# A change to a kernel

A Trainium2 kernel in raw Bass. Each change is traced through the code before it is run; then its result is given, and at the end why.

## The inputs

The reference program's inputs, by name, type and shape:

~~~text
x: float32 [6250, 256]
src: int32 [100000]
dst: int32 [100000]
edge_weight: float32 [100000]
L0_gnn_W_l: float32 [256, 256]
L0_gnn_b_l: float32 [256]
L0_gnn_W_r: float32 [256, 256]
L0_gnn_b_r: float32 [256]
L0_gnn_att: float32 [8, 32]
L0_gnn_bias: float32 [256]
L0_ffn_Wg: float32 [256, 8]
L0_ffn_bg: float32 [8]
L0_ffn_W1: float32 [8, 256, 512]
L0_ffn_b1: float32 [8, 512]
L0_ffn_W2: float32 [8, 512, 256]
L0_ffn_b2: float32 [8, 256]
~~~

## The kernel

This version passes the check below. Parts that the changes do not touch are left out, as marked.

~~~python
from contextlib import ExitStack
import concourse.bass as bass
from concourse import mybir
F32 = mybir.dt.float32
BF16 = mybir.dt.bfloat16
I32 = mybir.dt.int32
U32 = mybir.dt.uint32
ALU = mybir.AluOpType
ACT = mybir.ActivationFunctionType
AX = mybir.AxisListType
P = 128
N, D = 6250, 256
E = 100000
H, C = 8, 32
EXPERTS, HID = 8, 512
KD = D // P
KH = HID // P
SLOPE = 0.2
EPS = 1e-5
NT = 50
NODE_TILES = -(-N // P)
ET = -(-E // P)
EPAD = ET * P
ITEMS = -(-(ET + NODE_TILES - 1) // 64) * 64
QI = -(-ITEMS // P)
BLOCKS = P // H
U = ITEMS // BLOCKS
SCAN = U * P
PAD_DST = NODE_TILES * P - 1
# ... lines 30 to 35 stand in the diff
    def __call__(self, ins, constant=None):
        self.n += 1
        ins.then_inc(self.sem, 1)
        if constant is not None:
            goal = self.eng.to_reg(self.base + self.n)
            self.eng.wait_ge(constant, 1)
            self.eng.wait_ge(self.sem, goal)
            return
        self.eng.wait_ge(self.sem, self.base + self.n)
UN = 4
class Step:
# ... lines 47 to 49 left out
    def ahead(self, by):
        return Step(self.i, self.c + by)
    def slot(self, ring):
        return self.c % ring
    def turn(self, ring):
        return self.i * (UN // ring) + self.c // ring
def wait(eng, sem, value):
    if not (isinstance(value, int) and value <= 0):
        eng.wait_ge(sem, value)
def pipeline(eng, steps, stages):
    most, least = max(a for a, _ in stages), min(a for a, _ in stages)
    def at(i, c):
        for by, stage in stages:
            g = Step(i, c + by)
            if not isinstance(i, int) or 0 <= g.n < steps:
                stage(g)
    turns = (steps - max(most, 0)) // UN
    for c in range(-most, UN):
        at(0, c)
    with eng.Fori(1, turns) as i:
        for c in range(UN):
            at(i, c)
    for c in range(turns * UN, steps - least):
        at(0, c)
def build(nc, x, src, dst, edge_weight, W_l, b_l, W_r, b_r, att, bias, Wg, bg, W1, b1, W2, b2, out):
    with ExitStack() as whole:
        def keep(name, shape, dt=F32):
            return whole.enter_context(nc.sbuf_tensor(name, shape, dt))
        def dram(name, shape, dt=F32):
            return nc.dram_tensor(name, shape, dt, kind="Internal").ap()
        d = dict(
            src=dram("src_tiles", (ET, P), I32), dst=dram("dst_tiles", (ET, P), I32),
            weight=dram("weight_tiles", (ET, P)),
            key=dram("item_keys", (1 + QI * P * P, 1)),
            log_weight=dram("item_log_weights", (QI * P, P)), breaks=dram("item_breaks", (QI * P * P, 1), BF16),
# ... lines 85 to 91 stand in the diff
            iota=keep("iota_row", [P, P]), ones=keep("ones_row", [1, P]),
            X=keep("X", [P, NT, D]),
            slot_of=keep("slot_of", [P, NT, 2], I32), tile_expert=keep("tile_expert", [1, P], I32),
        )
        constants(nc, s)
        with ExitStack() as graph:
            def held(name, shape, dt=F32):
                s[name] = graph.enter_context(nc.sbuf_tensor(name, shape, dt))
            held("jrow", [1, QI * P], I32)
# ... lines 101 to 106 stand in the diff
                s["srcs"] = scope.enter_context(nc.sbuf_tensor("item_src", [P, QI * P], I32))
                schedule(nc, d, s, x, src, dst, edge_weight, W_l, b_l, W_r, b_r, bias)
                s["right"] = scope.enter_context(nc.sbuf_tensor("right_rows", [P, NT, 3, D], BF16))
                project(nc, d, s, W_l, b_l, W_r, b_r, bias)
                scores(nc, d, s, att)
            segment_softmax(nc, d, s)
            held("acc", [P, NT, D + H])
            aggregate(nc, d, s)
            with nc.sbuf_tensor("w1", [P, EXPERTS, KD, HID], F32) as s["w1"], \
                    nc.sbuf_tensor("b1_column", [P, EXPERTS, KH], F32) as s["b1"]:
                route(nc, s, Wg, bg, W1, b1)
                with nc.sbuf_tensor("w2", [P, EXPERTS, KH, D], F32) as s["w2"]:
# ... lines 119 to 121 left out
def constants(nc, s):
    set_, ramp = nc.alloc_semaphore("const_set"), nc.alloc_semaphore("const_ramp")
    with nc.Block() as block:
        @block.gpsimd
        def _(pool):
            nc.gpsimd.memset(s["ident"][:, :], 0.0).then_inc(set_, 1)
            nc.gpsimd.memset(s["identb"][:, :], 0.0).then_inc(set_, 1)
            nc.gpsimd.memset(s["ones"][:, :], 1.0)
            nc.gpsimd.iota(s["iota"][:, :], [[1, P]], base=0, channel_multiplier=0,
                           allow_small_or_imprecise_dtypes=True).then_inc(ramp, 1)
            pool.wait_ge(set_, 2)
            for m in ("ident", "identb"):
                nc.gpsimd.affine_select(out=s[m][:, :], in_=s[m][:, :], compare_op=ALU.not_equal, fill=1.0,
                                        base=0, pattern=[[-1, P]], channel_multiplier=1).then_inc(ramp, 1)
            pool.wait_ge(ramp, 3)
def schedule(nc, d, s, x, src, dst, edge_weight, W_l, b_l, W_r, b_r, bias):
    sem = nc.alloc_semaphore
# ... lines 139 to 146 left out
    stored, row_in, dve, numbered = sem("stored"), sem("row_in"), sem("dve_schedule"), sem("numbered")
    with ExitStack() as scope:
        def sb(name, shape, dt=F32):
            return scope.enter_context(nc.sbuf_tensor(name, shape, dt))
# ... lines 151 to 166 left out
        t_idx, j_idx, base = sb("t_idx", [P, QI], I32), sb("j_idx", [P, QI], I32), sb("base", [P, QI])
# ... lines 168 to 177 left out
        with nc.Block() as block:
            @block.gpsimd
            def _(pool):
                nc.gpsimd.memset(s["X"][:, N // P:NT, :], 0.0).then_inc(cleared, 1)
# ... lines 182 to 186 left out
                nc.gpsimd.iota(number[:, :], [[P, QI]], base=0, channel_multiplier=1,
                               allow_small_or_imprecise_dtypes=True).then_inc(numbered, 1)
                pool.wait_ge(items_done, 1)
                pool.wait_ge(padded, 16 * 6)
                for q in range(QI):
                    for i, (rows, table) in enumerate(((rows_d, "dst"), (rows_s, "src"), (rows_w, "weight"))):
                        nc.gpsimd.indirect_dma_start(
                            out=rows[:, q, :], out_offset=None, in_=d[table][:, :],
                            in_offset=bass.IndirectOffsetOnAxis(ap=t_idx[:, q:q + 1], axis=0),
                        ).then_inc(gathered[i], 16)
            @block.sync
            def _(sp):
# ... lines 199 to 205 left out
                sp.dma_start(d["key"][0:1, :], pad_k[:, :]).then_inc(stored, 16)
# ... lines 207 to 212 left out
                sp.dma_start(d["node_tile"].rearrange("(q p) o -> p (q o)", p=P), j_idx[:, :],
                             allow_slow_non_contiguous=True).then_inc(stored, 16)
                sp.wait_ge(local_done, 2)
                sp.dma_start(d["key"][1:1 + QI * P * P, :].rearrange("(q p e) o -> p q (e o)", p=P, q=QI),
                             key[:, :, :]).then_inc(stored, 16)
                sp.wait_ge(stored, 16 * 3)
# ... lines 219 to 223 left out
                sp.dma_start(d["log_weight"].rearrange("(q p) e -> p q e", p=P), rows_w[:, :, :]).then_inc(stored, 16)
                sp.wait_ge(breaks_done, 1)
                sp.dma_start(d["breaks"].rearrange("(q p e) o -> p q (e o)", p=P, q=QI), breaks[:, :, :]).then_inc(stored, 16)
                sp.wait_ge(stored, 16 * 5)
                sp.wait_ge(row_in, 16)
            @block.tensor
            def _(pe):
                pe.wait_ge(ends_done, 1)
                for a in range(2):
                    for b in range(2):
                        last = nc.tensor.matmul(ps[:, 2 * a + b, 0:half], s["ones"][0:1, :],
                                                offs[0:1, a, b * half:(b + 1) * half], start=True, stop=True)
                last.then_inc(spread, 1)
                for i in range(2 * QI):
                    pe.wait_ge(local_done, 1 if i < QI else 3)
                    if i >= 2:
                        pe.wait_ge(turned_copied, i - 1)
                    from_ = local if i < QI else sf
                    nc.tensor.transpose(pt[:, i % 2, 0:P], from_[:, i % QI, :], s["ident"][:, :]).then_inc(turned, 1)
            @block.scalar
            def _(act):
                full = N // P
                act.wait_ge(padded, 16 * 6)
                act.dma_start(s["X"][:, 0:full, :], x[0:full * P, :].rearrange("(t p) f -> p t f", p=P)).then_inc(s["x_in"], 16)
                act.wait_ge(cleared, 1)
                act.dma_start(s["X"][0:N - full * P, full, :], x[full * P:N, :]).then_inc(s["x_in"], 16)
# ... lines 250 to 255 left out
                for i in range(2 * QI):
                    act.wait_ge(turned, i + 1)
                    to = (s["dl"] if i < QI else s["srcs"])[:, (i % QI) * P:(i % QI + 1) * P]
                    nc.scalar.activation(to, pt[:, i % 2, 0:P], ACT.Copy).then_inc(turned_copied, 1)
# ... lines 260 to 262 left out
            def _(v):
# ... lines 264 to 280 left out
                v.wait_ge(numbered, 1)
# ... lines 282 to 291 left out
                nc.vector.tensor_scalar(j_idx[:, :], jt[:, :], float(NT - 1), None, ALU.min).then_inc(items_done, 1)
# ... lines 293 to 299 left out
                for q in range(QI):
                    last = nc.vector.tensor_scalar(local[:, q, :], df[:, q, :], base[:, q:q + 1], None, ALU.subtract)
                last.then_inc(local_done, 1)
                v.wait_ge(local_done, 1)
                step(nc.vector.tensor_scalar(live[:, :, :], local[:, :, :], 0.0, None, ALU.is_ge))
                step(nc.vector.scalar_tensor_tensor(live[:, :, :], local[:, :, :], float(P), live[:, :, :],
                                                    ALU.is_lt, ALU.mult))
                step(nc.vector.scalar_tensor_tensor(key[:, :, :], df[:, :, :], 1.0, live[:, :, :],
                                                    ALU.add, ALU.mult))
# ... lines 309 to 318 left out
                nc.vector.scalar_tensor_tensor(rows_w[:, :, :], no_weight[:, :, :], -BIG, rows_w[:, :, :],
                                               ALU.mult, ALU.add).then_inc(weights_done, 1)
                v.wait_ge(keys_back, 16)
                step(nc.vector.tensor_tensor(live[:, :, :], with_last[:, :, :], key[:, :, :], ALU.not_equal))
                nc.vector.tensor_scalar(breaks[:, :, :], live[:, :, :], -BIG, None, ALU.mult).then_inc(breaks_done, 1)
# ... lines 324 to 330 left out
def project(nc, d, s, W_l, b_l, W_r, b_r, bias):
    sem = nc.alloc_semaphore
    w_in = s["p_w_in"]
    zero_set, zeroed = sem("zero_set"), sem("zeroed")
# ... lines 335 to 337 left out
    stored = [sem(f"left_stored{i}") for i in range(4)]
    with ExitStack() as scope:
        def sb(name, shape, dt=F32):
            return scope.enter_context(nc.sbuf_tensor(name, shape, dt))
        X = s["X"]
        W, bb, mv, std = s["W"], s["bb"], s["mv"], s["std"]
# ... lines 344 to 350 stand in the diff
        def row(g):
            return X[:, bass.ds(g.n, 1), :].rearrange("p a f -> p (a f)")
        def part(g, c):
            return s["right"][:, bass.ds(g.n, 1), c, :].rearrange("p a f -> p (a f)")
# ... lines 355 to 361 stand in the diff
                    nc.gpsimd.tensor_tensor(row(g), row(g), bb[:, 2 * D:3 * D], ALU.add).then_inc(residual, 1)
# ... lines 363 to 372 stand in the diff
                    clear(g.n)
                pipeline(sp, NT, [(0, store)])
                for t in range(NT, SLOT_TILES // 2):
                    clear(t)
                sp.wait_ge(zeroed, 16 * (SLOT_TILES // 2))
                for k in range(4):
                    sp.wait_ge(stored[k], 16 * len(range(k, NT, 4)))
            @block.vector
            def _(v):
                v.wait_ge(w_in, 80)
                def norm(g):
                    wait(v, turned, g.n - 1)
                    nc.vector.tensor_scalar(xn[:, g.slot(2), :], row(g), mv[:, bass.ds(g.n, 1), 0],
                                            std[:, 2, bass.ds(g.n, 1)], ALU.subtract, ALU.mult).then_inc(normed, 1)
                def add_biases(g):
                    wait(v, projected, g.n + 1)
                    wait(v, stored[g.slot(4)], g.turn(4) * 16)
# ... lines 390 to 403 left out
                pipeline(v, NT, [(2, norm), (0, add_biases), (-1, take_high), (-2, take_middle)])
# ... lines 405 to 421 left out
            def _(pe):
                pe.wait_ge(w_in, 80)
                def turn(g):
                    wait(pe, normed, g.n + 1)
                    wait(pe, turned_copied, g.n - 1)
                    for h in range(KD):
                        last = nc.tensor.transpose(pt[:, g.slot(2), h * P:(h + 1) * P],
                                                   xn[:, g.slot(2), h * P:(h + 1) * P], s["ident"][:, :])
                    last.then_inc(turned, 1)
# ... lines 431 to 438 left out
G = 4
RING = 4
# ... lines 441 to 444 left out
def scores(nc, d, s, att):
    sem = nc.alloc_semaphore
    att_in, att_set = sem("att_in"), sem("att_set")
    listed = sem("listed")
# ... lines 449 to 453 left out
    with ExitStack() as scope:
        def sb(name, shape, dt=F32):
            return scope.enter_context(nc.sbuf_tensor(name, shape, dt))
        def pb(name, shape, dt=F32):
            return scope.enter_context(nc.psum_tensor(name, shape, dt))
        idx = sb("idx", [P, RING, G], I32)
        rows = sb("rows", [P, RING, G, D])
        hots = sb("hots", [P, 2, G, P], BF16)
        hotT = sb("hotT", [P, 2, G, P], BF16)
        S = sb("S", [P, G * D])
# ... lines 464 to 470 left out
        with nc.Block() as block:
            @block.gpsimd
            def _(pool):
                nc.gpsimd.memset(attm[:, :, :], 0.0).then_inc(att_set, 1)
                def gather(g):
                    r = g.slot(RING)
                    goals = ((listed, g.n + 1),
                             (spilled[r], g.turn(RING) * 16),
                             (summed, g.n - (RING - 1)))
                    goals = [(m, v if isinstance(v, int) else pool.to_reg(v)) for m, v in goals]
# ... lines 481 to 483 left out
                    for n in range(G):
                        nc.gpsimd.indirect_dma_start(
                            out=rows[:, r, n, :], out_offset=None, in_=d["left"][:, :],
                            in_offset=bass.IndirectOffsetOnAxis(ap=idx[:, r, n:n + 1], axis=0),
# ... lines 488 to 490 left out
            def _(sp):
                sp.wait_ge(att_set, 1)
                for h in range(H):
                    at = h * C
# ... lines 495 to 497 left out
                def spill(g):
                    r = g.slot(RING)
                    wait(sp, gathered[r], (g.turn(RING) + 1) * (16 * G))
                    sp.dma_start(d["rows"][bass.ds(g.n, 1), :, :].rearrange("a p f -> (a p) f"),
                                 rows[:, r, :, :].rearrange("p g f -> p (g f)")).then_inc(spilled[r], 16)
# ... lines 503 to 506 left out
            def _(v):
# ... lines 508 to 514 left out
                def add_and_leak(g):
                    r = g.slot(RING)
                    wait(v, spread, g.n + 1)
                    wait(v, gathered[r], (g.turn(RING) + 1) * (16 * G))
# ... lines 519 to 524 left out
                    nc.vector.scalar_tensor_tensor(L[:, g.slot(2), :], S[:, :], SLOPE, S[:, :],
                                                   ALU.mult, ALU.max).then_inc(leaked, 1)
                def list_sources(g):
                    r = g.slot(RING)
                    wait(v, gathered[r], g.turn(RING) * (16 * G))
                    nc.vector.tensor_copy(idx[:, r, :], s["srcs"][:, bass.ds(g.n * G, G)]).then_inc(listed, 1)
# ... lines 531 to 548 left out
            def _(pe):
# ... lines 550 to 557 left out
                def spread_rows(g):
# ... lines 559 to 575 left out
                def score(g):
                    wait(pe, turned_copied, g.n + 1)
                    wait(pe, kept, g.n)
                    for n in range(G):
                        for h in range(KD):
                            at = (n * KD + h) * P
# ... lines 582 to 586 left out
def segment_softmax(nc, d, s):
    sem = nc.alloc_semaphore
# ... lines 589 to 595 left out
    with ExitStack() as scope:
        def sb(name, shape, dt=F32):
            return scope.enter_context(nc.sbuf_tensor(name, shape, dt))
        A = sb("m_A", [P, SCAN])
        R = sb("m_R", [P, SCAN + 1])
# ... lines 601 to 603 left out
        rows = sb("m_rows", [1, 8, P])
# ... lines 605 to 607 left out
        with nc.sbuf_tensor("m_breaks", [BLOCKS, SCAN + 1], BF16) as breaks:
# ... lines 609 to 617 left out
        with nc.Block() as block:
            @block.sync
            def _(sp):
                sp.dma_start(breaks[:, 0:SCAN], d["breaks"][0:BLOCKS * SCAN, :]
                             .rearrange("(b e) o -> b (e o)", b=BLOCKS)).then_inc(inputs_in, 16)
                sp.dma_start(breaks[:, SCAN:SCAN + 1], d["breaks"][SCAN:SCAN + (BLOCKS - 1) * SCAN + 1, :][::SCAN, :],
                             allow_slow_non_contiguous=True).then_inc(inputs_in, 16)
                for h in range(H):
                    sp.dma_start(M[h * BLOCKS:(h + 1) * BLOCKS, :], d["log_weight"][0:ITEMS, :]
                                 .rearrange("(b u) e -> b (u e)", b=BLOCKS)).then_inc(logs_in, 16)
                for i, at in enumerate((1, SCAN)):
                    sp.dma_start(end_keys[:, i:i + 1, :].rearrange("a i b -> a (i b)"),
                                 d["key"][at:at + (BLOCKS - 1) * SCAN + 1, :][::SCAN, :].rearrange("b o -> o b"),
                                 allow_slow_non_contiguous=True).then_inc(ends_in, 16)
            @block.vector
            def _(v):
                step = Chain(v, dve)
                nc.vector.tensor_copy(to_heads[:, :].rearrange("p (h b) -> p h b", h=H),
                                      s["identb"][0:BLOCKS, 0:BLOCKS].unsqueeze(1)
                                      .to_broadcast([BLOCKS, H, BLOCKS])).then_inc(spreads, 1)
                def flatten(g):
                    wait(v, turned, g.n - 1)
                    nc.vector.tensor_copy(flat[:, g.slot(2), :].rearrange("p (u h b) -> p u h b", u=BY, h=H),
                                          by_block[:, bass.ds(g.n * BY, BY), :, :]).then_inc(flattened, 1)
# ... lines 642 to 662 left out
                def pass_on(onward):
                    to, from_ = slice(1, BLOCKS), slice(0, BLOCKS - 1)
                    if not onward:
                        to, from_ = from_, to
# ... lines 667 to 671 left out
                    nc.vector.tensor_scalar(rows[:, 3, :], rows[:, 3, :], -BIG, None, ALU.max).then_inc(to_col, 1)
# ... lines 673 to 700 left out
            def _(act):
                def copy_breaks(g):
                    wait(act, turned, g.n + 1)
                    nc.scalar.activation(of_turn(R, g), pb[:, g.slot(2), :], ACT.Copy).then_inc(breaks_copied, 1)
                pipeline(act, turns, [(0, copy_breaks)])
                nc.scalar.preload_act_table_set("natural_log_exp_and_others")
                def exp(g):
                    wait(act, shifted, g.n + 1)
                    nc.scalar.activation(flat[:, g.slot(2), :], flat[:, g.slot(2), :], ACT.Exp).then_inc(expd, 1)
                pipeline(act, turns, [(0, exp)])
            @block.tensor
            def _(pe):
                pe.wait_ge(spreads, 1)
                pe.wait_ge(inputs_in, 32)
                def turn(g):
                    wait(pe, flattened, g.n + 1)
                    wait(pe, scores_copied, g.n - 1)
                    wait(pe, breaks_copied, g.n - 1)
                    nc.tensor.matmul(pb[:, g.slot(2), :], to_heads[:, :], of_turn(breaks, g), start=True, stop=True)
                    for n in range(BY):
                        last = nc.tensor.transpose(pt[:, g.slot(2), n * P:(n + 1) * P],
                                                   flat[:, g.slot(2), n * P:(n + 1) * P], s["ident"][:, :])
                    last.then_inc(turned, 1)
# ... lines 724 to 727 left out
                for r in range(2):
# ... lines 729 to 734 left out
                    nc.tensor.matmul(pr[:, 0:1], rows[0:1, 3, :], s["ones"][0:1, 0:1], start=True, stop=True).then_inc(col, 1)
# ... lines 736 to 743 left out
def aggregate(nc, d, s):
    sem = nc.alloc_semaphore
# ... lines 746 to 748 left out
    summed, added = sem("a_summed"), sem("a_added")
    with ExitStack() as scope:
        def sb(name, shape, dt=F32):
            return scope.enter_context(nc.sbuf_tensor(name, shape, dt))
        rows = sb("a_rows", [P, RING, G, D])
# ... lines 754 to 757 left out
        acc = s["acc"]
        ps = scope.enter_context(nc.psum_tensor("a_ps", [P, 2, G, 512], F32))
        with nc.Block() as block:
            @block.gpsimd
            def _(pool):
                nc.gpsimd.memset(unit[:, :], 1.0).then_inc(cleared, 1)
                def weigh(g):
                    wait(pool, summed, g.n - (RING - 1))
                    wait(pool, loaded[g.slot(RING)], (g.turn(RING) + 1) * 16)
                    for n in range(G):
                        last = nc.gpsimd.tensor_tensor(
                            W[:, g.slot(RING), n, 0:D].rearrange("p (h c) -> p h c", c=C),
                            rows[:, g.slot(RING), n, 0:D].rearrange("p (h c) -> p h c", c=C),
                            s["alpha"][:, bass.ds(g.n * G + n, 1), :].rearrange("p a h -> p (a h)")
                            .unsqueeze(2).to_broadcast([P, H, C]), ALU.mult)
                    last.then_inc(weighted, 1)
                pipeline(pool, GROUPS, [(0, weigh)])
            @block.sync
            def _(sp):
                def load(g):
                    r = g.slot(RING)
                    wait(sp, weighted, g.n - (RING - 1))
                    sp.dma_start(rows[:, r, :, :].rearrange("p g f -> p (g f)"),
                                 d["rows"][bass.ds(g.n, 1), :, :].rearrange("a p f -> (a p) f")).then_inc(loaded[r], 16)
                pipeline(sp, GROUPS, [(0, load)])
# ... lines 783 to 800 left out
            def _(v):
                nc.vector.memset(acc[:, :, :], 0.0).then_inc(added, 2)
                regs = [nc.vector.alloc_register(f"acc_tile{n}") for n in range(UN * G)]
                tiles = []
                def add(n, half):
                    def stage(g):
                        if n == 0 and half == 0:
                            if g.c % UN == 0:
                                tiles[:] = node_tiles(nc.vector, regs, s, g)
                            wait(v, summed, g.n + 1)
                        to = acc[:, bass.ds(tiles[g.c % UN * G + n], 1), cut[half]:cut[half + 1]].rearrange("p a f -> p (a f)")
                        wait(v, added, g.n * (2 * G) + (2 * n + half + 1))
                        nc.vector.tensor_tensor(to, to, ps[:, g.slot(2), n, cut[half]:cut[half + 1]],
                                                ALU.add).then_inc(added, 1)
                    return stage
# ... lines 816 to 819 left out
            def _(pe):
                def sum_(g):
                    wait(pe, weighted, g.n + 1)
                    wait(pe, weights_put, g.n + 1)
                    wait(pe, hot, g.n + 1)
                    wait(pe, added, (g.n - 1) * (2 * G) + 2)
                    for n in range(G):
                        last = nc.tensor.matmul(ps[:, g.slot(2), n, 0:D + H], hots[:, g.slot(RING), n, :],
                                                W[:, g.slot(RING), n, :], start=True, stop=True)
                    last.then_inc(summed, 1)
                pipeline(pe, GROUPS, [(0, sum_)])
def route(nc, s, Wg, bg, W1, b1):
    sem = nc.alloc_semaphore
    measured = sem("r_measured")
    gate_in, dve, inverted, divided, added = sem("r_gate_in"), sem("dve_route"), sem("r_inverted"), sem("r_divided"), sem("r_added")
    sqrt_ready, sqrt_done, listed = sem("r_sqrt_ready"), sem("r_sqrt_done"), sem("r_listed")
# ... lines 836 to 838 left out
    with ExitStack() as scope:
        def sb(name, shape, dt=F32):
            return scope.enter_context(nc.sbuf_tensor(name, shape, dt))
        X, acc = s["X"], s["acc"]
# ... lines 843 to 848 left out
        before, every = sb("r_before", [P, P]), sb("r_every", [P, P])
# ... lines 850 to 856 left out
        both = sb("r_both", [P, NT, EXPERTS])
# ... lines 858 to 860 left out
        slot = sb("r_slot", [P, NT, EXPERTS])
# ... lines 862 to 868 left out
        with nc.Block() as block:
            @block.gpsimd
            def _(pool):
# ... lines 872 to 874 left out
                nc.gpsimd.iota(lane[:, :, :], [[0, NT], [1, EXPERTS]], base=0, channel_multiplier=0,
                               allow_small_or_imprecise_dtypes=True).then_inc(consts, 1)
                nc.gpsimd.iota(token[:, :], [[P, NT]], base=0, channel_multiplier=1,
                               allow_small_or_imprecise_dtypes=True).then_inc(consts, 1)
                pool.wait_ge(consts, 5)
                nc.gpsimd.affine_select(out=before[:, :], in_=before[:, :], compare_op=ALU.is_gt, fill=0.0,
                                        base=0, pattern=[[1, P]], channel_multiplier=-1).then_inc(consts, 1)
                pool.wait_ge(inverted, 1)
                def divide(g):
                    a = acc[:, bass.ds(g.n, 1), 0:D].rearrange("p a (h c) -> p (a h) c", h=H)
                    nc.gpsimd.tensor_tensor(a, a, inv[:, bass.ds(g.n, 1), :].rearrange("p a h -> p (a h)")
                                            .unsqueeze(2).to_broadcast([P, H, C]), ALU.mult).then_inc(divided, 1)
                pipeline(pool, NT, [(0, divide)])
            @block.sync
            def _(sp):
                sp.dma_start(wg[:, :, :], Wg.rearrange("(k p) e -> p k e", p=P)).then_inc(gate_in, 16)
                sp.dma_start(bgb[:, :], bg.partition_broadcast(P)).then_inc(gate_in, 16)
                for e in range(EXPERTS):
                    sp.dma_start(s["b1"][:, e, :], b1[e, :].rearrange("(m p) -> p m", p=P),
                                 allow_slow_non_contiguous=True).then_inc(w_in, 16)
                    sp.dma_start(s["w1"][:, e, :, :], W1[e, :, :].rearrange("(k p) f -> p k f", p=P)).then_inc(w_in, 16)
            @block.vector
            def _(v):
# ... lines 898 to 904 left out
                def add(g):
                    wait(v, divided, g.n + 1)
                    nc.vector.tensor_tensor(row(g), row(g), sums(g), ALU.add).then_inc(added, 1)
                def take_stats(g):
                    wait(v, added, g.n + 1)
                    nc.vector.bn_stats(stats[:, bass.ds(g.n, 1), :].rearrange("p a k -> p (a k)"), row(g)).then_inc(measured, 1)
# ... lines 911 to 913 left out
                def norm(g):
                    wait(v, turned, g.n - 3)
                    wait(v, listed, g.n - 3)
                    nc.vector.tensor_scalar(staged[:, g.slot(4), :], row(g), mv[:, bass.ds(g.n, 1), 0],
                                            std[:, 2, bass.ds(g.n, 1)], ALU.subtract, ALU.mult).then_inc(normed, 1)
# ... lines 919 to 936 left out
                nc.vector.tensor_tensor(both[:, :, :], pick[0][:, :, :], pick[1][:, :, :], ALU.add).then_inc(masked, 1)
# ... lines 938 to 957 left out
                step(nc.vector.tensor_copy(s["slot_of"][:, :, :], slot_f[:, :, :]))
                step(nc.vector.tensor_scalar(expert_f[:, :], s["iota"][0:1, :], tiles_cum[0:1, 0:1], None, ALU.is_ge))
                for e in range(1, EXPERTS - 1):
                    step(nc.vector.scalar_tensor_tensor(expert_f[:, :], s["iota"][0:1, :], tiles_cum[0:1, e:e + 1],
                                                        expert_f[:, :], ALU.is_ge, ALU.add))
                step(nc.vector.tensor_copy(s["tile_expert"][:, :], expert_f[:, :]))
            @block.scalar
            def _(act):
                act.wait_ge(sqrt_ready, 1)
                nc.scalar.activation(std[:, 1, :], std[:, 0, :], ACT.Sqrt).then_inc(sqrt_done, 1)
                def copy_turned(g):
                    wait(act, turned, g.n + 1)
                    wait(act, gated, g.n - 3)
                    nc.scalar.activation(xT[:, g.slot(4), :], pt[:, g.slot(4), 0:KD * P], ACT.Copy).then_inc(turned_copied, 1)
                def keep_normed(g):
                    wait(act, normed, g.n + 1)
                    nc.scalar.activation(acc[:, bass.ds(g.n, 1), 0:D].rearrange("p a f -> p (a f)"),
                                         staged[:, g.slot(4), :], ACT.Copy).then_inc(listed, 1)
                pipeline(act, NT, [(1, keep_normed), (0, copy_turned)])
            @block.tensor
            def _(pe):
                pe.wait_ge(gate_in, 32)
                def turn(g):
                    wait(pe, normed, g.n + 1)
                    wait(pe, turned_copied, g.n - 3)
                    for h in range(KD):
                        last = nc.tensor.transpose(pt[:, g.slot(4), h * P:(h + 1) * P],
                                                   staged[:, g.slot(4), h * P:(h + 1) * P], s["ident"][:, :])
                    last.then_inc(turned, 1)
                def gate(g):
                    wait(pe, turned_copied, g.n + 1)
                    for h in range(KD):
                        last = nc.tensor.matmul(pg[:, bass.ds(g.n, 1), :].rearrange("p a e -> p (a e)"),
# ... lines 991 to 993 left out
                pipeline(pe, NT, [(2, turn), (0, gate)])
                pe.wait_ge(consts, 6)
                pe.wait_ge(masked, 1)
                for a, m in enumerate((before, every)):
                    last = nc.tensor.matmul(pc[:, a, 0:TE], m[:, :], both[:, :, :].rearrange("p t e -> p (t e)"),
                                            start=True, stop=True)
                last.then_inc(counted, 1)
# ... lines 1001 to 1036 stand in the diff
        @block.sync
        def _(sp):
            for e in range(EXPERTS):
                sp.dma_start(s["w2"][:, e, :, :], W2[e, :, :].rearrange("(k p) f -> p k f", p=P)).then_inc(w_in, 16)
def experts(nc, d, s, b2):
    sem = nc.alloc_semaphore
    w_in, w_goal, b2_in = s["w_in"], 16 * 3 * EXPERTS, sem("e_b2_in")
# ... lines 1044 to 1056 stand in the diff
        y = sb("e_y", [P, 4, D])
        pt = scope.enter_context(nc.psum_tensor("e_pt", [P, 2, 512], F32))
        ph = scope.enter_context(nc.psum_tensor("e_ph", [P, 2, 512], F32))
        py = scope.enter_context(nc.psum_tensor("e_py", [P, 2, 512], F32))
        def expert_reader(eng, name, ahead=0):
            regs = [eng.alloc_register(f"{name}{c}") for c in range(UN)]
            first, held = [0], []
            def expert(g):
                if not held or (g.c - ahead) % UN == 0:
                    eng.load(regs, s["tile_expert"][0:1, bass.ds(g.n, UN)])
                    first[0], held[:] = g.c, [eng.snap(r, min_val=0, max_val=EXPERTS - 1) for r in regs]
                return held[g.c - first[0]]
            return expert
        with nc.Block() as block:
            @block.sync
            def _(sp):
                sp.dma_start(b2b[:, :, :], b2.rearrange("e f -> (e f)").partition_broadcast(P)
                             .rearrange("p (e f) -> p e f", e=EXPERTS)).then_inc(b2_in, 16)
# ... lines 1075 to 1093 stand in the diff
                    nc.vector.tensor_copy(w1_own[:, g.slot(2), :, :],
                                          w1[:, bass.ds(e, 1), :, :].rearrange("p a k f -> p (a k) f")
                                          ).then_inc(placed, 1)
                def copy_turned(g):
                    wait(v, turned, g.n + 1)
                    wait(v, up, g.n - 1)
                    nc.vector.tensor_copy(xT[:, g.slot(2), :], pt[:, g.slot(2), 0:D]).then_inc(turned_copied, 1)
                def add_b2(g):
                    r = g.slot(4)
# ... lines 1103 to 1108 stand in the diff
                pipeline(v, SLOT_TILES, [(2, copy_turned), (2, place), (0, add_b2)])
            @block.scalar
            def _(act):
                expert = expert_reader(nc.scalar, "b1_expert")
                act.wait_ge(w_in, w_goal)
                def gelu(g):
                    e = expert(g)
                    wait(act, up, g.n + 1)
                    wait(act, down, g.n - 1)
                    for m in range(KH):
                        last = nc.scalar.activation(hT[:, g.slot(2), m * P:(m + 1) * P], ph[:, g.slot(2), m * P:(m + 1) * P],
                                                    ACT.Gelu, bias=b1[:, bass.ds(e, 1), m])
                    last.then_inc(gelued, 1)
                pipeline(act, SLOT_TILES, [(0, gelu)])
            @block.tensor
            def _(pe):
                expert = expert_reader(nc.tensor, "w2_expert")
                def turn(g):
                    wait(pe, loaded[g.slot(4)], (g.turn(4) + 1) * 16)
                    wait(pe, turned_copied, g.n - 1)
                    for k in range(KD):
                        last = nc.tensor.transpose(pt[:, g.slot(2), k * P:(k + 1) * P],
                                                   x[:, g.slot(4), k * P:(k + 1) * P], s["ident"][:, :])
                    last.then_inc(turned, 1)
                def layer1(g):
                    wait(pe, turned_copied, g.n + 1)
                    wait(pe, placed, g.n + 1)
# ... lines 1136 to 1143 left out
                def layer2(g):
                    e = expert(g)
                    wait(pe, gelued, g.n + 1)
                    wait(pe, done, g.n - 1)
                    for m in range(KH):
                        last = nc.tensor.matmul(py[:, g.slot(2), 0:D], hT[:, g.slot(2), m * P:(m + 1) * P],
                                                w2[:, bass.ds(e, 1), m, :].rearrange("p a f -> p (a f)"),
                                                start=(m == 0), stop=(m == KH - 1))
                    last.then_inc(down, 1)
                pe.wait_ge(w_in, w_goal)
# ... lines 1154 to 1208 stand in the diff
    import numpy as np
    import concourse.bacc as bacc
    from concourse.bass_utils import run_bass_kernel_spmd
    nc = bacc.Bacc("TRN2", target_bir_lowering=False, num_devices=1)
    arrays, args = {}, []
# ... lines 1214 to 1217 left out
    args.append(nc.dram_tensor("out", (N, D), F32, kind="ExternalOutput").ap())
    build(nc, *args)
    return run_bass_kernel_spmd(nc, [arrays], core_ids=[0]).results[0]["out"]
~~~

## The check

Each version is built for the chip and then run in the instruction-level simulator with its race detector on. The run must end, and the outputs must be finite and agree with the reference within bounds. A version can fail by a data race, a semaphore race, a deadlock, NaN or inf, wrong values, a read of memory that it has not written, or a refusal by the build. The simulator fills memory that was never written with NaN and refuses most reads of bytes that still belong to an earlier tile. The race detector takes semaphore waits and drains, with what follows from them, as order. Queue order serves between TensorE's matmuls and transposes, except in the row-tile case below; on another engine it does not order a compute instruction's write after an earlier compute instruction's read, whatever the distance. It also counts as data races, when nothing orders them, two engines on one PSUM bank and 32-partition quadrant, reads included; two matmuls from different row tiles of one tiling mode into one bank and quadrant; and two Pool instructions in which different Q7 cores both read or both write the same 16 partitions, the cores being counted from each operand's start partition. A wait on an engine's compute instruction covers its earlier compute instructions. Most reads of SBUF or PSUM bytes last written under another tensor's name are refused, padding included.

## Change 1, to the kernel above

~~~diff
--- before.py
+++ after.py
@@ -30,6 +30,8 @@
 BIG = 1e30
 SLOT_TILES = -(-((2 * N + EXPERTS * (P - 1)) // P) // 4) * 4
 TINY_WEIGHT = 1e-19
+DX = D + 4
+NOWHERE = 2 * NT * P
 class Chain:
     def __init__(self, eng, sem, base=0):
         self.eng, self.sem, self.base, self.n = eng, sem, base, 0
@@ -85,7 +87,8 @@
             node_tile=dram("item_node_tile", (QI * P, 1), I32),
             left=dram("left_rows", (NT * P, D)),
             rows=dram("item_rows", (ITEMS // 4, P, 4 * D)),
-            slots_in=dram("slots_in", (SLOT_TILES * P, D)), slots_out=dram("slots_out", (SLOT_TILES * P, D)),
+            slots_in=dram("slots_in", (SLOT_TILES * P, DX)),
+            results=dram("results", (NOWHERE + SLOT_TILES * P, D)),
         )
         s = dict(
             ident=keep("ident", [P, P]), identb=keep("identb", [P, P], BF16),
@@ -101,6 +104,8 @@
             held("dl", [P, QI * P])
             with nc.sbuf_tensor("p_W", [P, KD, 2 * D], F32) as s["W"], nc.sbuf_tensor("p_b", [P, 3 * D], F32) as s["bb"], \
                     nc.sbuf_tensor("p_mv", [P, NT, 2], F32) as s["mv"], nc.sbuf_tensor("p_std", [P, 3, NT], F32) as s["std"]:
+                pass
+            with nc.sbuf_tensor("s_rows", [P, 4, 2, DX], F32) as s["spread_rows"]:
                 pass
             held("alpha", [P, ITEMS, H])
             with ExitStack() as scope:
@@ -344,7 +349,7 @@
         xn = sb("p_xn", [P, 2, D])
         xT = sb("p_xT", [P, 2, KD * P])
         y = sb("p_y", [P, 4, 2 * D])
-        zero = sb("p_zero", [P, 2 * D])
+        zero = sb("p_zero", [P, 2, DX])
         r1, r2 = sb("p_r1", [P, 2, D]), sb("p_r2", [P, 2, D])
         pt = scope.enter_context(nc.psum_tensor("p_pt", [P, 2, 512], F32))
         py = scope.enter_context(nc.psum_tensor("p_py", [P, 2, 512], F32))
@@ -355,7 +360,8 @@
         with nc.Block() as block:
             @block.gpsimd
             def _(pool):
-                nc.gpsimd.memset(zero[:, :], 0.0).then_inc(zero_set, 1)
+                nc.gpsimd.memset(zero[:, :, 0:D], 0.0).then_inc(zero_set, 1)
+                nc.gpsimd.memset(zero[:, :, D:DX], float(NOWHERE)).then_inc(zero_set, 1)
                 pool.wait_ge(w_in, 80)
                 def add_bias(g):
                     wait(pool, normed, g.n + 1)
@@ -363,10 +369,10 @@
                 pipeline(pool, NT, [(0, add_bias)])
             @block.sync
             def _(sp):
-                sp.wait_ge(zero_set, 1)
+                sp.wait_ge(zero_set, 2)
                 def clear(t):
                     sp.dma_start(d["slots_in"][bass.ds(t * (2 * P), 2 * P), :].rearrange("(p a) f -> p (a f)", a=2),
-                                 zero[:, :]).then_inc(zeroed, 16)
+                                 zero[:, :, :].rearrange("p a f -> p (a f)")).then_inc(zeroed, 16)
                 def store(g):
                     wait(sp, biased, g.n + 1)
                     sp.dma_start(d["left"][bass.ds(g.n * P, P), :], y[:, g.slot(4), 0:D]).then_inc(stored[g.slot(4)], 16)
@@ -1001,36 +1007,42 @@
 def spread_tokens(nc, d, s, W2):
     sem = nc.alloc_semaphore
     w_in = s["w_in"]
-    copied, indexed, first = sem("s_copied"), sem("s_indexed"), sem("s_first")
+    rows = s["spread_rows"]
+    copied, placed, first = sem("s_copied"), sem("s_placed"), sem("s_first")
     sent = [sem(f"s_sent{i}") for i in range(4)]
     last_tile = NODE_TILES - 1
     rest = N - last_tile * P
-    with nc.sbuf_tensor("s_word", [P, 1], F32) as word, nc.sbuf_tensor("s_rows", [P, 4, D], F32) as rows, nc.sbuf_tensor("s_idx", [P, 4, 2], I32) as idx, \
+    with nc.sbuf_tensor("s_word", [P, 1], F32) as word, nc.sbuf_tensor("s_idx", [P, 4, 2], I32) as idx, nc.sbuf_tensor("s_place", [P, NT, 2], F32) as place, \
             nc.Block() as block:
         @block.gpsimd
         def _(pool):
+            nc.gpsimd.iota(place[:, :, :], [[P, NT], [NT * P, 2]], base=0, channel_multiplier=1,
+                           allow_small_or_imprecise_dtypes=True).then_inc(placed, 1)
             nc.gpsimd.memset(word[:, :], 0.0).then_inc(first, 1)
             def send(g, parts=P):
                 r = g.slot(4)
-                goals = [(m, v if isinstance(v, int) else pool.to_reg(v)) for m, v in ((copied, 2 * g.n + 2),)]
+                goals = [(m, v if isinstance(v, int) else pool.to_reg(v)) for m, v in ((copied, 3 * g.n + 3),)]
                 pool.wait_ge(first, 1)
                 for m, v in goals:
                     wait(pool, m, v)
                 for k in range(2):
                     nc.gpsimd.indirect_dma_start(
                         out=d["slots_in"][:, :], out_offset=bass.IndirectOffsetOnAxis(ap=idx[0:parts, r, k:k + 1], axis=0),
-                        in_=rows[0:parts, r, :], in_offset=None).then_inc(sent[r], 16)
+                        in_=rows[0:parts, r, k, :], in_offset=None).then_inc(sent[r], 16)
             pipeline(pool, last_tile, [(0, send)])
             send(Step(0, last_tile), rest)
             for r in range(4):
                 pool.wait_ge(sent[r], 32 * len(range(r, NODE_TILES, 4)))
         @block.vector
         def _(v):
+            v.wait_ge(placed, 1)
             def copy(g):
                 r = g.slot(4)
                 wait(v, sent[r], g.turn(4) * 32)
-                nc.vector.tensor_copy(rows[:, r, :], s["acc"][:, bass.ds(g.n, 1), 0:D]
-                                      .rearrange("p a f -> p (a f)")).then_inc(copied, 1)
+                nc.vector.tensor_copy(rows[:, r, :, 0:D], s["acc"][:, bass.ds(g.n, 1), 0:D]
+                                      .to_broadcast([P, 2, D])).then_inc(copied, 1)
+                nc.vector.tensor_copy(rows[:, r, :, D:DX], place[:, bass.ds(g.n, 1), :].rearrange("p a k -> p (a k)")
+                                      .unsqueeze(2).to_broadcast([P, 2, DX - D])).then_inc(copied, 1)
                 nc.vector.tensor_copy(idx[:, r, :], s["slot_of"][:, bass.ds(g.n, 1), :]
                                       .rearrange("p a k -> p (a k)")).then_inc(copied, 1)
             pipeline(v, NODE_TILES, [(0, copy)])
@@ -1044,13 +1056,18 @@
     loaded = [sem(f"e_loaded{i}") for i in range(4)]
     stored = [sem(f"e_stored{i}") for i in range(4)]
     turned, turned_copied, placed, up = sem("e_turned"), sem("e_turned_copied"), sem("e_placed"), sem("e_up")
+    taken, started, numbered, parted = sem("e_taken"), sem("e_started"), sem("e_numbered"), sem("e_parted")
     gelued, down, done = sem("e_gelued"), sem("e_down"), sem("e_done")
     with ExitStack() as scope:
         def sb(name, shape, dt=F32):
             return scope.enter_context(nc.sbuf_tensor(name, shape, dt))
         w1, w2, b1 = s["w1"], s["w2"], s["b1"]
         b2b = sb("e_b2", [P, EXPERTS, D])
-        x = sb("e_x", [P, 4, D])
+        x = sb("e_x", [P, 4, DX])
+        goes_to = sb("e_goes_to", [P, 4, 1], I32)
+        slot_number = sb("e_slot_number", [P, SLOT_TILES])
+        apart = sb("e_apart", [P, 4, 1])
+        word = sb("e_word", [P, 1])
         xT = sb("e_xT", [P, 2, D])
         w1_own = sb("e_w1_own", [P, 2, KD, HID])
         hT = sb("e_hT", [P, 2, HID])
@@ -1075,19 +1092,32 @@
                 def load(g):
                     r = g.slot(4)
                     wait(sp, turned, g.n - 3)
+                    wait(sp, taken, g.n - 3)
                     sp.dma_start(x[:, r, :], d["slots_in"][bass.ds(g.n * P, P), :]).then_inc(loaded[r], 16)
-                def store(g):
+                pipeline(sp, SLOT_TILES, [(4, load)])
+            @block.gpsimd
+            def _(pool):
+                nc.gpsimd.iota(slot_number[:, :], [[P, SLOT_TILES]], base=0, channel_multiplier=1,
+                               allow_small_or_imprecise_dtypes=True).then_inc(numbered, 1)
+                nc.gpsimd.memset(word[:, :], 0.0).then_inc(started, 1)
+                def send(g):
                     r = g.slot(4)
-                    wait(sp, done, g.n + 1)
-                    sp.dma_start(d["slots_out"][bass.ds(g.n * P, P), :], y[:, r, :]).then_inc(stored[r], 16)
-                pipeline(sp, SLOT_TILES, [(4, load), (-1, store)])
+                    goals = [(m, g.n + 1 if isinstance(g.n, int) else pool.to_reg(g.n + 1)) for m in (taken, done)]
+                    pool.wait_ge(started, 1)
+                    for m, v in goals:
+                        wait(pool, m, v)
+                    nc.gpsimd.indirect_dma_start(
+                        out=d["results"][:, :], out_offset=bass.IndirectOffsetOnAxis(ap=goes_to[:, r, 0:1], axis=0),
+                        in_=y[:, r, :], in_offset=None).then_inc(stored[r], 16)
+                pipeline(pool, SLOT_TILES, [(0, send)])
                 for r in range(4):
-                    sp.wait_ge(stored[r], 16 * (SLOT_TILES // 4))
+                    pool.wait_ge(stored[r], 16 * (SLOT_TILES // 4))
             @block.vector
             def _(v):
                 expert, next_expert = expert_reader(nc.vector, "b2_expert"), expert_reader(nc.vector, "w1_expert", 2)
                 v.wait_ge(b2_in, 16)
                 v.wait_ge(w_in, w_goal)
+                v.wait_ge(numbered, 1)
                 def place(g):
                     e = next_expert(g)
                     wait(v, up, g.n - 1)
@@ -1103,6 +1133,10 @@
                     e = expert(g)
                     wait(v, down, g.n + 1)
                     wait(v, stored[r], g.turn(4) * 16)
+                    nc.vector.scalar_tensor_tensor(apart[:, r, :], x[:, r, D:D + 1], float(NOWHERE),
+                                                   slot_number[:, bass.ds(g.n, 1)], ALU.is_ge, ALU.mult).then_inc(parted, 1)
+                    wait(v, parted, g.n + 1)
+                    nc.vector.tensor_tensor(goes_to[:, r, :], x[:, r, D:D + 1], apart[:, r, :], ALU.add).then_inc(taken, 1)
                     nc.vector.tensor_tensor(y[:, r, :], py[:, g.slot(2), 0:D],
                                             b2b[:, bass.ds(e, 1), :].rearrange("p a f -> p (a f)"),
                                             ALU.add).then_inc(done, 1)
@@ -1154,55 +1188,35 @@
                 pipeline(pe, SLOT_TILES, [(2, turn), (1, layer1), (0, layer2)])
 def combine(nc, d, s, out):
     sem = nc.alloc_semaphore
-    started = sem("c_started")
-    listed, first, added = sem("c_listed"), sem("c_first"), sem("c_added")
-    fetched = [sem(f"c_fetched{i}") for i in range(4)]
-    stored = sem("c_stored")
-    last_tile = NODE_TILES - 1
-    rest = N - last_tile * P
-    with nc.sbuf_tensor("c_rows", [P, 4, 2, D], F32) as rows, nc.sbuf_tensor("c_idx", [P, 4, 2], I32) as idx, \
-            nc.sbuf_tensor("c_sum", [P, 2, D], F32) as both, nc.sbuf_tensor("c_word", [P, 1], F32) as word, \
-            nc.Block() as block:
-        @block.gpsimd
-        def _(pool):
-            def fetch(g):
-                r = g.slot(4)
-                goals = [(m, v if isinstance(v, int) else pool.to_reg(v))
-                         for m, v in ((listed, g.n + 1), (added, g.n - 3))]
-                pool.wait_ge(started, 1)
-                for m, v in goals:
-                    wait(pool, m, v)
+    by = 8
+    full = N // P
+    rest = N - full * P
+    chunks = [(P, t, min(by, full - t)) for t in range(0, full, by)] + [(rest, full, 1)] * (rest > 0)
+    fetched = [sem(f"c_fetched{i}") for i in range(len(chunks))]
+    first, added, stored = sem("c_first"), sem("c_added"), sem("c_stored")
+    with nc.sbuf_tensor("c_rows", [P, 2, NODE_TILES, D], F32) as rows, nc.Block() as block:
+        @block.sync
+        def _(sp):
+            for i, (parts, t, n) in enumerate(chunks):
                 for k in range(2):
-                    nc.gpsimd.indirect_dma_start(
-                        out=rows[:, r, k, :], out_offset=None, in_=d["slots_out"][:, :],
-                        in_offset=bass.IndirectOffsetOnAxis(ap=idx[:, r, k:k + 1], axis=0)).then_inc(fetched[r], 16)
-            nc.gpsimd.memset(word[:, :], 0.0).then_inc(started, 1)
-            pipeline(pool, NODE_TILES, [(0, fetch)])
+                    at = (k * NT + t) * P
+                    sp.dma_start(rows[0:parts, k, t:t + n, :], d["results"][at:at + parts * n, :]
+                                 .rearrange("(t p) f -> p t f", p=parts)).then_inc(fetched[i], 16)
         @block.vector
         def _(v):
-            def list_slots(g):
-                wait(v, fetched[g.slot(4)], g.turn(4) * 32)
-                nc.vector.tensor_copy(idx[:, g.slot(4), :], s["slot_of"][:, bass.ds(g.n, 1), :]
-                                      .rearrange("p a k -> p (a k)")).then_inc(listed, 1)
-            def add(g):
-                r = g.slot(4)
-                xi = s["X"][:, bass.ds(g.n, 1), :].rearrange("p a f -> p (a f)")
-                wait(v, fetched[r], (g.turn(4) + 1) * 32)
-                wait(v, added, g.n - 1)
-                nc.vector.tensor_tensor(both[:, g.slot(2), :], rows[:, r, 0, :], rows[:, r, 1, :], ALU.add).then_inc(first, 1)
-                wait(v, first, g.n + 1)
-                nc.vector.tensor_tensor(xi, xi, both[:, g.slot(2), :], ALU.add).then_inc(added, 1)
-            pipeline(v, NODE_TILES, [(4, list_slots), (0, add)])
-        @block.sync
-        def _(sp):
-            by = 8
-            for t in range(0, last_tile, by):
-                sp.wait_ge(added, t + by)
-                sp.dma_start(out[t * P:(t + by) * P, :].rearrange("(t p) f -> p t f", p=P),
-                             s["X"][:, t:t + by, :]).then_inc(stored, 16)
-            sp.wait_ge(added, NODE_TILES)
-            sp.dma_start(out[last_tile * P:N, :], s["X"][0:rest, last_tile, :]).then_inc(stored, 16)
-            sp.wait_ge(stored, 16 * (last_tile // by + 1))
+            for i, (parts, t, n) in enumerate(chunks):
+                to = s["X"][0:parts, t:t + n, :]
+                v.wait_ge(fetched[i], 32)
+                nc.vector.tensor_tensor(to, to, rows[0:parts, 0, t:t + n, :], ALU.add).then_inc(first, 1)
+                v.wait_ge(first, i + 1)
+                nc.vector.tensor_tensor(to, to, rows[0:parts, 1, t:t + n, :], ALU.add).then_inc(added, 1)
+        @block.scalar
+        def _(act):
+            for i, (parts, t, n) in enumerate(chunks):
+                act.wait_ge(added, i + 1)
+                act.dma_start(out[t * P:t * P + parts * n, :].rearrange("(t p) f -> p t f", p=parts),
+                              s["X"][0:parts, t:t + n, :]).then_inc(stored, 16)
+            act.wait_ge(stored, 16 * len(chunks))
 _INS = ["x", "src", "dst", "edge_weight", "L0_gnn_W_l", "L0_gnn_b_l", "L0_gnn_W_r", "L0_gnn_b_r", "L0_gnn_att",
         "L0_gnn_bias", "L0_ffn_Wg", "L0_ffn_bg", "L0_ffn_W1", "L0_ffn_b1", "L0_ffn_W2", "L0_ffn_b2"]
 def kernel(**inputs):
~~~

### Trace

1. Hunks in order.
- Constants: `DX = D + 4` = 260, `NOWHERE = 2 * NT * P` = 12800.
- `build`, DRAM: `slots_in` rows grow to 260 floats. `slots_out` becomes `results` of 12800 + SLOT_TILES·128 rows.
- `build`, SBUF: `s_rows` [P,4,2,260] is opened with body `pass`, before `alpha`.
- `project`: `zero` is [P,2,260], two memsets, `zero_set` reaches 2.
- `spread_tokens`: `place` iota, three vector copies a tile, `copied` 3n+3.
- `experts`: `x` widened; `goes_to`, `slot_number`, `apart`, `word`; semaphores `taken`, `started`, `numbered`, `parted`. Stores move from SP to indirect scatters on Pool.
- `combine`: rewritten as plain loads, two adds per chunk, stores from the Activation queue.

2. Sizes. (2·6250 + 8·127)//128 = 13516//128 = 105, rounded up to a multiple of 4: SLOT_TILES = 108. ITEMS = 832, NODE_TILES = 49, QI = 7. `results` has 12800 + 13824 = 26624 rows.

3. Who owns the bytes of `s_rows`? It is released at `pass`, so `alpha` (26624 bytes a partition) may take the same address; `s_rows` is 4·2·260·4 = 8320 bytes. `alpha` is last read in `aggregate`, an earlier block. In `spread_tokens`, `copy` writes `rows[:, r, :, 0:D]` and `rows[:, r, :, D:DX]`, together all 260 columns of both k, before `send` reads `rows[0:parts, r, k, :]` behind `copied`. No byte named `s_rows` is read before that name wrote it. `alpha` stays held across `route`, so nothing of `route` lands there.

4. Clears. `zero[:, :, 0:D]` and `zero[:, :, D:DX]` cover the tensor; `sp.wait_ge(zero_set, 2)` needs both. `clear(t)` views 256 rows as 128 × 520, matching `zero`'s `p (a f)` of 520. 50 clears in the loop plus t = 50..53 make 54 = SLOT_TILES//2, the count in the `zeroed` wait. Every slot row starts as 256 zeros and four 12800s.

5. `place`: iota `[[P, NT], [NT * P, 2]]`, multiplier 1, gives 128t + 6400k + p. Largest is 128·49 + 6400 + 127 = 12799, below NOWHERE and exact in fp32. `v.wait_ge(placed, 1)` orders its first read.

6. Spread counts. Tile 0: copies raise `copied` to 3, send waits 3·0+3. Tile 20: 63. Tile 48: 147, sent with 106 partitions. Slot reuse, tile 4: `sent[0]` ≥ 32, both scatters of tile 0, covers `rows` and `idx`. Broadcast shapes: [P,1,256] to [P,2,256], and [P,2,1] to [P,2,4], equal to the outputs. The final `sent` waits end the block with the data landed.

7. Does the vector engine read `x[:, r, D:D + 1]` before the load lands? `add_b2` has no wait on `loaded`. It waits `down` ≥ n+1; layer2(n) follows, on the tensor engine, turn(n), which waited `loaded[g.slot(4)]`. The vector engine also took `turned` in `copy_turned`. Ordered through the semaphore chain.

8. Can `x` be overwritten early? load(n) waits `turned` and `taken` ≥ n−3. For n = 4 that is `taken` ≥ 1, incremented by the tensor_tensor that reads x of tile 0; the earlier `apart` instruction is covered by it and by the `parted` wait.

9. `apart` is a vector-only buffer, and vector queue order does not order a write after a read. Tile 4 writes `apart[:, 0, :]`, read at tile 0 by the `goes_to` add. Before it stands `wait(v, stored[r], g.turn(4) * 16)` = 16 on `stored[0]`, from send(0), which waited `taken` ≥ 1. That chain puts the read first. At tile 104 the value is 26·16, sends up to tile 100. The same wait frees `goes_to` and `y`. Read after write within a tile: `wait(v, parted, g.n + 1)`; the Trainium skill demands such a semaphore on the Vector engine.

10. Destinations. A real slot: 12800 is not reached, apart = 0, goes_to = place. A padding slot: apart = slot number, goes_to = 12800 + up to 13823 = 26623, the last row of `results`. Token places are unique and padding rows are unique, so unordered scatters hit different rows, and the rule on repeated indices in one scatter is met. The fp32 sum is integral, written to I32; all operands are [P,1] SBUF starting at partition 0.

11. Deadlock? At trip n the vector engine runs copy_turned(n+2), needing turn(n+2), load(n+2), hence `taken` ≥ n−1, the add_b2(n−2) of an earlier trip. Tensor engine turn(n+2) has the same need and layer2(n−2) is ahead of it, in an earlier trip. add_b2(n) needs send(n−4), needing `taken`, `done` ≥ n−3. No cycle. SP pipeline with lead 4: turns = 104//4 = 26, first trip loads 0..7, last Fori trip ends at 25·4 + 3 + 4 = 107, tail empty. Pool: turns 27, ends at 107; final waits 16·27 match the 27 sends per slot.

12. New Pool instructions: `iota` and `memset` write different tensors. `slot_number` is read after `numbered`. The scatters are SWDGE from Pool with [P,1] I32 offsets, as required for indirect DMA.

13. `combine`. full = 48, rest = 106; chunks t = 0,8,…,40 with n = 8, then (106, 48, 1): seven. Loads read rows (k·50 + t)·128 onward. For chunk 6, k = 1: 98·128 = 12544..12649, exactly the 106 rows placed. No padding row or unwritten row is read. Each `fetched[i]` gets two loads and the wait is for the full 32. First add, `first` ≥ i+1, second add, `added` ≥ i+1, then the store; `stored` 16·7. Results landed because Pool waited all `stored` in `experts`. The sum is X plus both rows, as before up to association.

14. Space for `c_rows`: 2·49·256·4 = 100352 bytes. With X 51200 and about 2.7 KiB of kept rows, some 154 KB, under 208 KiB. If `jrow`, `dl`, `alpha`, `acc` (86592) were still held it would not fit, and the call lines 119 to 121 are left out. However, those with w1 and w2 total about 206160, leaving under 7 KiB, while the old `experts` already needed about 30 KB. So in the passing code `experts`, and `combine` after it, must run once the graph tensors are released. The growth of `experts` itself is about 0.5 KiB.

15. Semaphores rise by about five; the total is not printed in full. No removed block leaves a visible waiter: `indexed`, `listed`, `fetch` go with their own users.

16. Weighing: no fault found. The riskiest access is the vector-only `apart` and the Pool-scattered `goes_to`, closed by `wait(v, stored[r], g.turn(4) * 16)`; the reused `s_rows` address is closed by the two full-width copies. Residual doubt lies in the unseen call sites and the space for `c_rows`. The forecast is that the version passes.

Verdict before the run: it passes the check (chance of passing: 86 in 100).

### Result

The version passed the check.

## Why change 1 passed

A near version failed with a data race:

~~~text
RaceCondition: Single-core race (core 0)
WRITE(results) without proper synchronization with prior op WRITE(results) that updates e_stored3 to 400, but this WRITE only waited on e_stored3 >= 384. Both are SDMA packets (numbered per (queue, engine) ring, over the whole run, in the order their producers registered them): prior is packet #1050 on SWDGE queue 0 (qPoolDynamic) engine 14; current is packet #1052 on SWDGE queue 0 (qPoolDynamic) engine 14: same ring (engine 14), but no packet from #1050 up to (not including) #1052 carries DMB or WB, and a bit on the later packet itself orders nothing before it. Remedy: DMB or WB on the earlie [cut]
[cut]
~~~

From that version to this one (the hunks that bear on the fault; 3 others are left out):

~~~diff
--- before.py
+++ after.py
@@ -89,5 +89,5 @@
             rows=dram("item_rows", (ITEMS // 4, P, 4 * D)),
             slots_in=dram("slots_in", (SLOT_TILES * P, DX)),
-            results=dram("results", (NOWHERE + 2 * P, D)),
+            results=dram("results", (NOWHERE + SLOT_TILES * P, D)),
         )
         s = dict(
@@ -362,6 +362,5 @@
             def _(pool):
                 nc.gpsimd.memset(zero[:, :, 0:D], 0.0).then_inc(zero_set, 1)
-                nc.gpsimd.iota(zero[:, :, D:DX], [[1, 2], [0, DX - D]], base=NOWHERE, channel_multiplier=2,
-                               allow_small_or_imprecise_dtypes=True).then_inc(zero_set, 1)
+                nc.gpsimd.memset(zero[:, :, D:DX], float(NOWHERE)).then_inc(zero_set, 1)
                 pool.wait_ge(w_in, 80)
                 def add_bias(g):
@@ -1097,4 +1098,6 @@
             @block.gpsimd
             def _(pool):
+                nc.gpsimd.iota(slot_number[:, :], [[P, SLOT_TILES]], base=0, channel_multiplier=1,
+                               allow_small_or_imprecise_dtypes=True).then_inc(numbered, 1)
                 nc.gpsimd.memset(word[:, :], 0.0).then_inc(started, 1)
                 def send(g):
@@ -1130,5 +1134,8 @@
                     wait(v, down, g.n + 1)
                     wait(v, stored[r], g.turn(4) * 16)
-                    nc.vector.tensor_copy(goes_to[:, r, :], x[:, r, D:D + 1]).then_inc(taken, 1)
+                    nc.vector.scalar_tensor_tensor(apart[:, r, :], x[:, r, D:D + 1], float(NOWHERE),
+                                                   slot_number[:, bass.ds(g.n, 1)], ALU.is_ge, ALU.mult).then_inc(parted, 1)
+                    wait(v, parted, g.n + 1)
+                    nc.vector.tensor_tensor(goes_to[:, r, :], x[:, r, D:D + 1], apart[:, r, :], ALU.add).then_inc(taken, 1)
                     nc.vector.tensor_tensor(y[:, r, :], py[:, g.slot(2), 0:D],
                                             b2b[:, bass.ds(e, 1), :].rearrange("p a f -> p (a f)"),
~~~

The easiest place to break is the destination of padding slots, since nothing orders two Pool scatters of tiles fewer than four apart. Every cleared row carries 12800. A padding slot adds its own number through `slot_number[:, bass.ds(g.n, 1)], ALU.is_ge, ALU.mult`, so it goes to 12800 + 128t + p, at most 26623, inside `NOWHERE + SLOT_TILES * P` = 26624 rows. Token places stay below 12800 and are unique. No two scatters meet, so no order is needed.

The near version marked cleared rows with `[[1, 2], [0, DX - D]], base=NOWHERE, channel_multiplier=2`: 256 destinations, repeated every two tiles. Its message fits tiles 99 and 101, likely: the send of tile 99 brings `e_stored3` to 25·16 = 400. Tile 101's send inherits, through `done`, only the wait of tile 99's `add_b2`, `g.turn(4) * 16` = 384. Both odd tiles write padding rows from 12928 to 13055 of `results`.

The deciding rule is in the message and the Trainium skill's DMA page: DMAs sharing an engine and ring are not thereby ordered; completion semaphores order them. `combine` reads no row from 12800 up, so chip damage from the near version's race appears unlikely (not run).

The trace in hindsight. The forecast was right. Step 10 decided it: "Token places are unique and padding rows are unique, so unordered scatters hit different rows", which is exactly what the near version lacked. Step 9 closes slot reuse of `apart`, `goes_to` and `y`; step 16 ranked that above the destinations, though the near run broke on destinations. The recounts agree: 108 slot tiles, last row 26623, last place 12799, 26·16 at tile 104, 27 sends per slot, seven chunks, 206160 bytes, five more semaphores. Step 14 inferred from space alone, with lines 119 to 121 left out, that the graph tensors are released before `experts`; step 15's semaphore total was also not printed. The pass settles the space and semaphore doubts for the build only.

To carry over. When indirect scatters from several in-flight tiles write one DRAM tensor, compute the destination of every row, discarded padding included, and check that rows repeat across tiles only where a completion wait separates the scatters.
